# A change to a kernel

A Trainium2 kernel in raw Bass. Each change is traced through the code before it is run; then its result is given, and at the end why.

## The inputs

From the reference program:

~~~python
kernel_name = 'mk_adj_resnorm_d2_adj_r2_fb0e44'
_drawn_inputs = setup_inputs
def setup_inputs(seed: int=0):
    np.random.seed(seed)
    _w = jnp.asarray
    def _rec_inputs():
        import jax
        import jax.numpy as jnp
        _gk = jax.random.key(seed)
        x = -0.0002928 + 1 * jax.random.normal(jax.random.fold_in(_gk, 1), (32, 256, 256), jnp.float32)
        _w = (1.0 + jnp.arange(256, dtype=jnp.float32)) ** (-0.5)
        _w = _w / _w.mean()
        _pij = jnp.clip(0.015625 * _w[:, None] * _w[None, :], 0.0, 1.0)
        _a = jax.random.uniform(jax.random.fold_in(_gk, 2), (32, 256, 256)) < _pij
        _a = jnp.logical_or(_a, jnp.swapaxes(_a, -1, -2))
        _a = jnp.logical_or(_a, jnp.eye(256, dtype=bool))
        _af = _a.astype(jnp.float32)
        _af = _af * jax.random.uniform(jax.random.fold_in(_gk, 3), (32, 256, 256), jnp.float32, 0.05, 1)
        adj = _af
        return (x, adj)
    x, adj = _rec_inputs()
    def _L0_gnn_setup():
        import jax, jax.numpy as jnp
        import numpy as np
        B, N, DIN, DOUT, K = (4, 1024, 256, 256, 3)
        key = jax.random.key(seed)
        ks = jax.random.split(key, 8)
        X = jax.random.normal(ks[0], (B, N, DIN), dtype=jnp.float32)
        A = jax.random.uniform(ks[1], (B, N, N), dtype=jnp.float32)
        Wv = jax.random.normal(ks[2], (DIN, DOUT), dtype=jnp.float32) * 0.02
        bv = jax.random.normal(ks[3], (DOUT,), dtype=jnp.float32) * 0.02
        aw = jax.random.normal(ks[4], (2 * DOUT, 1), dtype=jnp.float32) * 0.05
        ab = jax.random.normal(ks[5], (1,), dtype=jnp.float32) * 0.05
        Wk = jax.random.normal(ks[6], (K, DIN, DOUT), dtype=jnp.float32) * 0.02
        bk = jax.random.normal(ks[7], (K, DOUT), dtype=jnp.float32) * 0.02
        return {'X': X, 'A': A, 'Wv': Wv, 'bv': bv, 'aw': aw, 'ab': ab, 'Wk': Wk, 'bk': bk}
    _L0_gnn_all = _L0_gnn_setup()
    _L0_gnn_in = {k: v for k, v in _L0_gnn_all.items() if k in ('Wv', 'bv', 'aw', 'ab', 'Wk', 'bk')}
    del _L0_gnn_all
    def _L1_gnn_setup():
        import jax, jax.numpy as jnp
        import numpy as np
        EPS = 1e-06
        key = jax.random.key(seed)
        k1, k2, k3 = jax.random.split(key, 3)
        B, N, F, O = (8, 2048, 256, 256)
        x = jax.random.normal(k1, (B, N, F), dtype=jnp.float32)
        adj = jax.random.uniform(k2, (B, N, N), dtype=jnp.float32)
        W = jax.random.normal(k3, (O, 2 * F), dtype=jnp.float32) * (1.0 / np.sqrt(2 * F))
        return {'x': x, 'adj': adj, 'W': W}
    _L1_gnn_all = _L1_gnn_setup()
    _L1_gnn_in = {k: v for k, v in _L1_gnn_all.items() if k in ('W',)}
    del _L1_gnn_all
    return {'x': x, 'adj': adj, 'L0_gnn_Wv': _L0_gnn_in['Wv'], 'L0_gnn_bv': _L0_gnn_in['bv'], 'L0_gnn_aw': _L0_gnn_in['aw'], 'L0_gnn_ab': _L0_gnn_in['ab'], 'L0_gnn_Wk': _L0_gnn_in['Wk'], 'L0_gnn_bk': _L0_gnn_in['bk'], 'L1_gnn_W': _L1_gnn_in['W']}
def setup_inputs(seed=0):
    import zlib
    import numpy as np
    out = dict(_drawn_inputs(seed))
    spreads = {}
    factors = {'L0_gnn_Wv': 3.249, 'L0_gnn_bv': 8.0, 'L0_gnn_aw': 3.373}
    for name, (base, spread) in spreads.items():
        noise = np.random.default_rng([zlib.crc32(name.encode()), seed]).standard_normal(out[name].shape)
        drawn = base * np.exp(spread * noise) if base else spread * noise
        out[name] = jnp.asarray(drawn.astype(out[name].dtype))
    for name, factor in factors.items():
        out[name] = (out[name] * factor).astype(out[name].dtype)
    return out
~~~

## The kernel

This version passes the check below. Parts that the changes do not touch are left out, as marked.

~~~python
import concourse.bass as bass
from concourse import mybir
from contextlib import ExitStack
def build(nc, x_in, adj_in, wv_in, bv_in, aw_in, ab_in, wk_in, bk_in, w1_in, out):
    f32, f32r = mybir.dt.float32, mybir.dt.float32r
    ALU, ACT, AX = mybir.AluOpType, mybir.ActivationFunctionType, mybir.AxisListType
    GRAPHS, N, D = x_in.shape
    P = 128
    NB = N // P
    DB = D // P
    LN_EPS, SUM_EPS, DEG_EPS, SLOPE = 1e-5, 1e-12, 1e-6, 0.2
    COLS = 4
    SJ, SI, SI_SLOPED = 0, 1, 2
    TILE = 32
    UNROLL = 4
    TILED = 2
    LAST = GRAPHS - 1
    FIRST_LOOPED = 2
    LOOPED = (GRAPHS - 2 - FIRST_LOOPED) // UNROLL * UNROLL
    AFTER = range(FIRST_LOOPED + LOOPED, LAST)
    CLOCK_TRANSPOSES = 8, 8, 4
    x_rows = x_in.rearrange("g (b p) d -> g p b d", p=P)
# ... lines 23 to 25 left out
    def here(base, c):
        return not isinstance(base, int) or 0 <= c < GRAPHS
    def done(base, c):
        return base + (c + 1)
    def done_tiled(base, c):
        return base + (c - TILED + 1)
    def landed_tiles(base, c):
        return landed(base, c - TILED, P // TILE)
    def done_block(base, c, b):
        return base * NB + (c * NB + b + 1)
    def landed(base, c, transfers=1):
        return base * (8 * transfers) + 16 * transfers * (c // 2 + 1)
    ctx = ExitStack()
    with ctx:
        def sb(name, shape, dt=f32):
            return ctx.enter_context(nc.sbuf_tensor(name, shape, dt))
        def sem(name):
            return ctx.enter_context(nc.semaphore(name))
# ... lines 44 to 47 left out
        xt_hi, xt_lo = sb("xt_hi", [P, 2, DB, N], f32r), sb("xt_lo", [P, 2, DB, N], f32r)
        u_hi, u_lo = sb("u_hi", [P, 2, NB, D], f32r), sb("u_lo", [P, 2, NB, D], f32r)
        v_hi, v_lo = sb("v_hi", [P, NB, D], f32r), sb("v_lo", [P, NB, D], f32r)
        tt_hi, tt_lo = sb("tt_hi", [P, NB, N], f32r), sb("tt_lo", [P, NB, N], f32r)
        bt_hi, bt_lo = sb("bt_hi", [P, 2, NB, N], f32r), sb("bt_lo", [P, 2, NB, N], f32r)
# ... lines 53 to 56 left out
        badj = sb("badj", [P, NB, N])
# ... lines 58 to 61 left out
        scores = sb("scores", [P, NB, COLS])
# ... lines 63 to 68 left out
        w2_hi, w2_lo = sb("w2_hi", [P, DB, D + COLS], f32r), sb("w2_lo", [P, DB, D + COLS], f32r)
        w10_hi, w10_lo = sb("w10_hi", [P, DB, 2 * D], f32r), sb("w10_lo", [P, DB, 2 * D], f32r)
        wax_hi, wax_lo = sb("wax_hi", [P, DB, 2 * D], f32r), sb("wax_lo", [P, DB, 2 * D], f32r)
        wk = sb("wk", [P, 3, DB, D])
# ... lines 73 to 77 left out
        w2s = sb("w2s", [P, DB, COLS])
        score_scratch = sb("score_scratch", [P, 6, D])
        const_parts, score_const = sb("const_parts", [P, 3]), sb("score_const", [P, COLS])
        minus_half, minus_one, ln_eps = sb("minus_half", [P, NB]), sb("minus_one", [P, NB]), sb("ln_eps", [P, NB])
        ident = sb("ident", [P, P])
        def bank(name, shape):
            return ctx.enter_context(nc.psum_tensor(name, shape, f32))
        u_ps = bank("u_ps", [P, 2, 512])
        vh_ps = bank("vh_ps", [P, 2, 512])
        go_ps = bank("go_ps", [P, 2, 512])
        ta_ps = bank("ta_ps", [P, 2, 256])
        tb_ps = bank("tb_ps", [P, 2, 256])
        sj_ps = u_ps[:, :, 384:512]
        v_ps, h_ps = vh_ps[:, :, 0:D], vh_ps[:, :, D:2 * D]
        g_ps, o_ps = go_ps[:, :, 0:D], go_ps[:, :, D:2 * D]
# ... lines 93 to 97 left out
        s_wk = [sem(f"s_wk{i}") for i in range(3)]
        s_wcat, s_wv, s_const_in, s_bk = sem("s_wcat"), sem("s_wv"), sem("s_const_in"), sem("s_bk")
        s_ident0, s_ident, s_half = sem("s_ident0"), sem("s_ident"), sem("s_half")
        s_wt = sem("s_wt")
        s_whi, s_wlo = sem("s_whi"), sem("s_wlo")
        W2, W2_COLS, W1, W0, WX, WA = range(1, 7)
        s_cols, s_parts, s_const = sem("s_cols"), sem("s_parts"), sem("s_const")
        s_bias01, s_bias = sem("s_bias01"), sem("s_bias")
        p_u, p_sj, p_tt, p_bt = sem("p_u"), sem("p_sj"), sem("p_tt"), sem("p_bt")
        p_v, p_h, p_x1t, p_g, p_o = sem("p_v"), sem("p_h"), sem("p_x1t"), sem("p_g"), sem("p_o")
        a_xt, a_u, a_tt, a_bt = sem("a_xt"), sem("a_u"), sem("a_tt"), sem("a_bt")
        a_v, a_x1t, a_g, a_exp, a_deg = sem("a_v"), sem("a_x1t"), sem("a_g"), sem("a_exp"), sem("a_deg")
        p_xt, v_xt, xt_split = sem("p_xt"), sem("v_xt"), sem("xt_split")
        v_u, v_tt, v_bt = sem("v_u"), sem("v_tt"), sem("v_bt")
        v_v, v_x1t, v_g = sem("v_v"), sem("v_x1t"), sem("v_g")
        v_degc, v_deg = sem("v_degc"), sem("v_deg")
        v_alpha, v_sum, v_inv, v_exp = sem("v_alpha"), sem("v_sum"), sem("v_inv"), sem("v_exp")
        v_hb, v_y1, v_mv1 = sem("v_hb"), sem("v_y1"), sem("v_mv1")
        v_y2, v_mv2 = sem("v_y2"), sem("v_mv2")
        g_t, g_badj, g_x1, g_res = sem("g_t"), sem("g_badj"), sem("g_x1"), sem("g_res")
        g_scales, v_x1, v_res = sem("g_scales"), sem("v_x1"), sem("v_res")
        block = ctx.enter_context(nc.Block())
        @block.sync
        def _(sp):
            def load_x(base, c):
                if here(base, c):
                    if here(base, c - 2):
                        sp.wait_ge(v_y1, done(base, c - 2))
                    sp.dma_start(x[:, c % 2], x_rows[base + c]).then_inc(s_x[c % 2], 16)
            def load_tiles(base, c):
                if here(base, c):
                    if here(base, c - 2 - TILED):
                        sp.wait_ge(v_xt, done_tiled(base, c - 2))
                    for t in range(P // TILE):
                        sp.dma_start(xs[t * TILE:(t + 1) * TILE, c % 2], x_tiles[base + c, t]).then_inc(s_xs[c % 2], 16)
            def load_adj(base, c):
                if not here(base, c):
                    return
                if here(base, c - 2):
                    sp.wait_ge(v_alpha, done(base, c - 2))
                    sp.wait_ge(g_badj, done(base, c - 2))
                sp.dma_start(adj[:, c % 2], adj_rows[base + c]).then_inc(s_adj[c % 2], 16)
            def store(base, c):
                if here(base, c):
                    sp.wait_ge(g_res, done(base, c))
                    sp.dma_start(out_rows[base + c], res[:, c % 2]).then_inc(s_res[c % 2], 16)
            def iteration(base, k):
                load_tiles(base, k + 2)
                load_adj(base, k + 2)
                load_x(base, k + 1)
                store(base, k - 2)
            def load_wk(i):
                sp.dma_start(wk[:, i], wk_in[i].rearrange("(b p) d -> p b d", p=P)).then_inc(s_wk[i], 16)
            load_x(0, 0)
            load_wk(2)
            load_adj(0, 0)
            load_x(0, 1)
            sp.dma_start(bv[:], bv_in.rearrange("(one d) -> one d", one=1).broadcast_to([P, D])).then_inc(s_const_in, 16)
            sp.dma_start(ab[:], ab_in.rearrange("(one d) -> one d", one=1).broadcast_to([P, 1])).then_inc(s_const_in, 16)
            load_wk(1)
            load_wk(0)
            sp.dma_start(wcat[:], w1_in.rearrange("(b p) f -> p b f", p=P)).then_inc(s_wcat, 16)
            load_adj(0, 1)
            sp.dma_start(bk[:], bk_in.rearrange("(one k) d -> one k d", one=1).broadcast_to([P, 3, D])).then_inc(s_bk, 16)
            load_tiles(0, 2)
            load_adj(0, 2)
            iteration(0, 1)
            with sp.Fori(0, LOOPED // UNROLL) as group:
# ... lines 166 to 177 left out
        def _(gp):
# ... lines 179 to 186 left out
            def row_scales(layer, mv):
                nc.gpsimd.tensor_tensor(ln_var[:, layer], mv[:, :, 1], ln_eps[:], ALU.add)
                nc.gpsimd.tensor_tensor(ln_shift[:, layer], mv[:, :, 0], minus_one[:], ALU.mult)
                gp.drain()
                nc.gpsimd.tensor_tensor(ln_rstd[:, layer], ln_var[:, layer], minus_half[:], ALU.pow)
                gp.drain()
                return nc.gpsimd.tensor_tensor(ln_shift[:, layer], ln_shift[:, layer], ln_rstd[:, layer], ALU.mult)
# ... lines 194 to 200 left out
            def normalise_block0(nth, src, dst, finished):
                row_scales(0, mv1).then_inc(g_scales, 1)
                gp.wait_ge(g_scales, nth)
                nc.gpsimd.tensor_scalar(dst[:, 0], src[:, 0], ln_rstd[:, 0, 0:1], ln_shift[:, 0, 0:1],
                                        ALU.mult, ALU.add).then_inc(finished, 1)
            def split_xt(base, c):
                if here(base, c):
                    gp.wait_ge(a_xt, done(base, c))
                    nc.gpsimd.tensor_tensor(xt_lo[:, c % 2], xt[:], xt_hi[:, c % 2].bitcast(f32),
                                            ALU.subtract).then_inc(xt_split, 1)
            def scale_t(base, c):
                if here(base, c):
                    gp.wait_ge(v_inv, done(base, c))
                    nc.gpsimd.tensor_tensor(trans[:], trans[:], row_inv[:, :, None].broadcast_to([P, NB, N]),
                                            ALU.mult).then_inc(g_t, 1)
            def make_b(base, c):
                if here(base, c):
                    gp.wait_ge(v_deg, done(base, c))
                    if here(base, c - 1):
                        gp.wait_ge(p_bt, done(base, c - 1))
                    nc.gpsimd.tensor_tensor(badj[:], adj[:, c % 2],
                                            deg_inv[:, :, None].broadcast_to([P, NB, N]), ALU.mult).then_inc(g_badj, 1)
            def normalise_first(base, c):
                gp.wait_ge(v_mv1, done(base, c))
                normalise(0, mv1, y1[:], x1[:, c % 2], g_x1)
            def normalise_second(base, c):
                if here(base, c):
                    gp.wait_ge(v_mv2, done(base, c))
                    if here(base, c - 2):
                        gp.wait_ge(s_res[c % 2], landed(base, c - 2))
                    normalise(1, mv2, y2[:], res[:, c % 2], g_res)
            def iteration(base, k):
                make_b(base, k)
                normalise_second(base, k - 2)
                split_xt(base, k + 2)
                scale_t(base, k + 1)
                normalise_first(base, k)
            make_b(0, 0)
            scale_t(0, 0)
            split_xt(0, 2)
            scale_t(0, 1)
            normalise_first(0, 0)
            iteration(0, 1)
            with gp.Fori(0, LOOPED // UNROLL) as group:
                for k in range(FIRST_LOOPED, FIRST_LOOPED + UNROLL):
                    iteration(group * UNROLL, k)
# ... lines 247 to 249 left out
            normalise_second(0, LAST - 2)
            gp.wait_ge(v_mv1, done(0, LAST))
            normalise_block0(1, y1[:], x1[:, LAST % 2], g_x1)
            normalise_second(0, LAST - 1)
# ... lines 254 to 257 left out
        def _(act):
            def high(dst, src, finished):
                nc.scalar.activation(dst, src, ACT.Copy).then_inc(finished, 1)
            act.dma_start(wv[:], wv_in.rearrange("(b p) d -> p b d", p=P)).then_inc(s_wv, 16)
            act.dma_start(aw[:], aw_in.rearrange("(h d) one -> one h d", d=D).broadcast_to([P, 2, D])).then_inc(s_wv, 16)
            def exponentials(base, c):
                if not here(base, c):
                    return
                act.wait_ge(p_sj, done(base, c))
                for b in range(NB):
                    nc.scalar.activation(steep[:, b].rearrange("p (j q) -> p j q", q=P), sj_ps, ACT.Exp,
                                         bias=scores[:, b, SI:SI + 1])
                    last = nc.scalar.activation(gentle[:, b].rearrange("p (j q) -> p j q", q=P), sj_ps, ACT.Exp,
                                                bias=scores[:, b, SI_SLOPED:SI_SLOPED + 1], scale=SLOPE)
                last.then_inc(a_exp, 1)
            def degrees(base, c):
                if here(base, c):
                    act.wait_ge(s_adj[c % 2], landed(base, c))
                    for b in range(NB):
                        last = nc.scalar.activation(deg_scratch[:, b], adj[:, c % 2, b], ACT.Copy,
                                                    accum_out=deg[:, b:b + 1])
                    last.then_inc(a_deg, 1)
            def high_xt(base, c):
                if here(base, c):
                    act.wait_ge(v_xt, done_tiled(base, c))
                    high(xt_hi[:, c % 2], xt[:], a_xt)
            def high_u(base, c):
                if here(base, c):
                    act.wait_ge(p_u, done(base, c))
                    high(u_hi[:, c % 2], u_ps[:, :, 0:D], a_u)
            def high_t(base, c):
                act.wait_ge(p_tt, done(base, c))
                high(tt_hi[:], tb_ps[:], a_tt)
            def high_v(base, c):
                act.wait_ge(p_v, done(base, c))
                high(v_hi[:], v_ps, a_v)
            def high_b(base, c):
                act.wait_ge(p_bt, done(base, c))
                high(bt_hi[:, c % 2], tb_ps[:], a_bt)
            def high_x1(base, c):
                act.wait_ge(p_x1t, done(base, c))
                high(x1t_hi[:], ta_ps[:], a_x1t)
            def high_g(base, c, g_bank=g_ps):
                for b in range(NB):
                    act.wait_ge(p_g, done_block(base, c, b))
                    high(g_hi[:, b], g_bank[:, b], a_g)
            def iteration(base, k):
                high_t(base, k)
                if k != 1:
                    high_u(base, k + 1)
                high_x1(base, k - 1)
                high_v(base, k)
                high_b(base, k)
                exponentials(base, k + 1)
                high_xt(base, k + 2)
                high_g(base, k - 1)
                degrees(base, k + 1)
            def high_first_xt(c):
                act.wait_ge(p_xt, done(0, c))
                high(xt_hi[:, c], tb_ps[:], a_xt)
            high_first_xt(0)
            act.wait_ge(s_wk[2], 16)
            high(w2_hi[:, :, 0:D], wk[:, 2], s_whi)
            act.wait_ge(s_cols, 1)
            high(w2_hi[:, :, D:D + COLS], w2s[:], s_whi)
            high_first_xt(1)
            degrees(0, 0)
            high_u(0, 0)
            act.wait_ge(s_wk[1], 16)
            high(w10_hi[:, :, 0:D], wk[:, 1], s_whi)
            act.wait_ge(s_wk[0], 16)
            high(w10_hi[:, :, D:2 * D], wk[:, 0], s_whi)
            exponentials(0, 0)
            high_b(0, 0)
            high_u(0, 1)
            high_t(0, 0)
            high_xt(0, 2)
            exponentials(0, 1)
            high_v(0, 0)
            act.wait_ge(s_wt, 1)
            high(wax_hi[:, :, D:2 * D], g_ps, s_whi)
            high(wax_hi[:, :, 0:D], o_ps, s_whi)
            high_u(0, 2)
            act.wait_ge(v_deg, done(0, 0))
            degrees(0, 1)
            iteration(0, 1)
            with act.Fori(0, LOOPED // UNROLL) as group:
                for k in range(FIRST_LOOPED, FIRST_LOOPED + UNROLL):
                    iteration(group * UNROLL, k)
# ... lines 347 to 360 left out
        def _(dve):
            def low(dst, src, hi, finished):
                nc.vector.tensor_tensor(dst, src, hi.bitcast(f32), ALU.subtract).then_inc(finished, 1)
            def score_columns():
                nc.vector.memset(w2s[:], 0.0).then_inc(s_parts, 1)
                nc.vector.memset(score_const[:], 0.0).then_inc(s_parts, 1)
                dve.wait_ge(s_parts, 2)
                dve.wait_ge(s_wv, 16 * 2)
                for b in range(DB):
                    for col in (SJ, SI):
                        nc.vector.scalar_tensor_tensor(score_scratch[:, 2 * b + col], wv[:, b], 1.0, aw[:, col],
                                                       ALU.mult, ALU.mult,
                                                       accum_out=w2s[:, b, col:col + 1]).then_inc(s_parts, 1)
                dve.wait_ge(s_parts, 2 + 4)
                nc.vector.tensor_scalar(w2s[:, :, SI_SLOPED], w2s[:, :, SI], SLOPE, None, ALU.mult).then_inc(s_cols, 1)
            def score_constant():
                dve.wait_ge(s_const_in, 16 * 2)
                for col in (SJ, SI):
                    nc.vector.scalar_tensor_tensor(score_scratch[:, 4 + col], bv[:], 1.0, aw[:, col], ALU.mult,
                                                   ALU.mult, accum_out=const_parts[:, col:col + 1]).then_inc(s_parts, 1)
                dve.wait_ge(s_parts, 2 + 6)
                nc.vector.scalar_tensor_tensor(score_const[:, SI:SI + 1], const_parts[:, 0:1], ab[:],
                                               const_parts[:, 1:2], ALU.add, ALU.add).then_inc(s_const, 1)
                dve.wait_ge(s_const, 1)
                nc.vector.tensor_scalar(score_const[:, SI_SLOPED:SI_SLOPED + 1], score_const[:, SI:SI + 1], SLOPE,
                                        None, ALU.mult).then_inc(s_const, 1)
                dve.wait_ge(s_const, 2)
            def summed_biases():
                dve.wait_ge(s_bk, 16)
                nc.vector.tensor_tensor(bias01[:], bk[:, 0], bk[:, 1], ALU.add).then_inc(s_bias01, 1)
                dve.wait_ge(s_bias01, 1)
                nc.vector.tensor_tensor(bias[:], bias01[:], bk[:, 2], ALU.add).then_inc(s_bias, 1)
                dve.wait_ge(s_bias, 1)
            def degrees(base, c):
                if here(base, c):
                    if here(base, c - 1):
                        dve.wait_ge(g_badj, done(base, c - 1))
                    dve.wait_ge(a_deg, done(base, c))
                    nc.vector.tensor_scalar(deg_inv[:], deg[:], DEG_EPS, None, ALU.max).then_inc(v_degc, 1)
                    dve.wait_ge(v_degc, done(base, c))
                    nc.vector.reciprocal(deg_inv[:], deg_inv[:]).then_inc(v_deg, 1)
            def split_u(base, c):
                if here(base, c):
                    dve.wait_ge(a_u, done(base, c))
                    nc.vector.tensor_tensor(scores[:], u_ps[:, :, D:D + COLS],
                                            score_const[:, None, :].broadcast_to([P, NB, COLS]), ALU.add)
                    low(u_lo[:, c % 2], u_ps[:, :, 0:D], u_hi[:, c % 2], v_u)
            def transpose_x(base, c):
                if here(base, c):
                    if here(base, c - 1 - TILED):
                        dve.wait_ge(xt_split, done(base, c - 1))
                    dve.wait_ge(s_xs[c % 2], landed_tiles(base, c))
                    nc.vector.transpose(xt[:].rearrange("p d n -> p (d n)"),
                                        xs[:, c % 2].rearrange("p d q b -> p (d q b)")).then_inc(v_xt, 1)
            def larger_exponential(base, c):
                if here(base, c):
                    dve.wait_ge(a_exp, done(base, c))
                    nc.vector.tensor_tensor(steep[:], steep[:], gentle[:], ALU.max).then_inc(v_exp, 1)
            def edge_weights(base, c):
                if here(base, c):
                    dve.wait_ge(v_exp, done(base, c))
                    dve.wait_ge(s_adj[c % 2], landed(base, c))
                    for b in range(NB):
                        last = nc.vector.scalar_tensor_tensor(trans[:, b], adj[:, c % 2, b], 1.0, steep[:, b],
                                                              ALU.mult, ALU.mult, accum_out=row_sum[:, b:b + 1])
                    last.then_inc(v_alpha, 1)
            def row_inverse(base, c):
                if here(base, c):
                    dve.wait_ge(v_alpha, done(base, c))
                    nc.vector.tensor_scalar(row_inv[:], row_sum[:], SUM_EPS, None, ALU.add).then_inc(v_sum, 1)
                    dve.wait_ge(v_sum, done(base, c))
                    nc.vector.reciprocal(row_inv[:], row_inv[:]).then_inc(v_inv, 1)
            def statistics(base, c, y, written, bn, mv, finished):
# ... lines 434 to 439 left out
                last.then_inc(finished, 1)
            def low_t(base, c):
                dve.wait_ge(a_tt, done(base, c))
                low(tt_lo[:], tb_ps[:], tt_hi[:], v_tt)
            def low_v(base, c):
                dve.wait_ge(a_v, done(base, c))
                low(v_lo[:], v_ps, v_hi[:], v_v)
            def low_b(base, c):
                dve.wait_ge(a_bt, done(base, c))
                low(bt_lo[:, c % 2], tb_ps[:], bt_hi[:, c % 2], v_bt)
            def low_x1(base, c):
                dve.wait_ge(a_x1t, done(base, c))
                low(x1t_lo[:], ta_ps[:], x1t_hi[:], v_x1t)
            def low_g(base, c, g_bank=g_ps):
                for b in range(NB):
                    dve.wait_ge(a_g, done_block(base, c, b))
                    low(g_lo[:, b], g_bank[:, b], g_hi[:, b], v_g)
            def add_bias(base, c):
                dve.wait_ge(p_h, done(base, c))
                nc.vector.tensor_tensor(y1[:], h_ps, bias[:, None, :].broadcast_to([P, NB, D]),
                                        ALU.add).then_inc(v_hb, 1)
            def add_x(base, c):
                dve.wait_ge(v_hb, done(base, c))
                dve.wait_ge(s_x[c % 2], landed(base, c))
                nc.vector.scalar_tensor_tensor(y1[:], y1[:], 0.0, x[:, c % 2], ALU.max, ALU.add).then_inc(v_y1, 1)
                statistics(base, c, y1[:], v_y1, bn1[:], mv1[:], v_mv1)
            def add_x1(base, c):
                if here(base, c):
                    dve.wait_ge(p_o, done(base, c))
                    if here(base, c - 1):
                        dve.wait_ge(g_res, done(base, c - 1))
                    nc.vector.scalar_tensor_tensor(y2[:], o_ps, 0.0, x1[:, c % 2], ALU.max, ALU.add).then_inc(v_y2, 1)
                    statistics(base, c, y2[:], v_y2, bn2[:], mv2[:], v_mv2)
            def iteration(base, k):
                degrees(base, k)
                add_x1(base, k - 2)
                low_t(base, k)
                if k != 1:
                    split_u(base, k + 1)
                low_x1(base, k - 1)
                low_v(base, k)
                low_b(base, k)
                transpose_x(base, k + 2)
                larger_exponential(base, k + 1)
                low_g(base, k - 1)
                edge_weights(base, k + 1)
                add_bias(base, k)
                row_inverse(base, k + 1)
                add_x(base, k)
            def low_first_xt(c):
                dve.wait_ge(a_xt, done(0, c))
                low(xt_lo[:, c], tb_ps[:], xt_hi[:, c], xt_split)
            low_first_xt(0)
            score_columns()
            dve.wait_ge(s_whi, W2)
            low(w2_lo[:, :, 0:D], wk[:, 2], w2_hi[:, :, 0:D], s_wlo)
            dve.wait_ge(s_whi, W2_COLS)
            low(w2_lo[:, :, D:D + COLS], w2s[:], w2_hi[:, :, D:D + COLS], s_wlo)
            low_first_xt(1)
            score_constant()
            degrees(0, 0)
            split_u(0, 0)
            dve.wait_ge(s_whi, W1)
            low(w10_lo[:, :, 0:D], wk[:, 1], w10_hi[:, :, 0:D], s_wlo)
            dve.wait_ge(s_whi, W0)
            low(w10_lo[:, :, D:2 * D], wk[:, 0], w10_hi[:, :, D:2 * D], s_wlo)
            larger_exponential(0, 0)
            edge_weights(0, 0)
            row_inverse(0, 0)
            low_b(0, 0)
            transpose_x(0, 2)
            split_u(0, 1)
            low_t(0, 0)
            summed_biases()
            larger_exponential(0, 1)
            low_v(0, 0)
            edge_weights(0, 1)
            row_inverse(0, 1)
            dve.wait_ge(s_whi, WA)
            low(wax_lo[:, :, D:2 * D], g_ps, wax_hi[:, :, D:2 * D], s_wlo)
            low(wax_lo[:, :, 0:D], o_ps, wax_hi[:, :, 0:D], s_wlo)
            split_u(0, 2)
            add_bias(0, 0)
            add_x(0, 0)
            iteration(0, 1)
            with dve.Fori(0, LOOPED // UNROLL) as group:
                for k in range(FIRST_LOOPED, FIRST_LOOPED + UNROLL):
                    iteration(group * UNROLL, k)
            for k in AFTER:
                iteration(0, k)
            def last_statistics(written):
                for b in range(NB):
                    dve.wait_ge(written, done(0, LAST) + b)
                    nc.vector.bn_stats(bn1[:, b], y1[:, b])
                dve.drain()
                for b in range(NB):
                    last = nc.vector.bn_aggr(mv1[:, b], bn1[:, b])
                last.then_inc(v_mv1, 1)
            def normalise_block1(nth, dst, finished):
                dve.wait_ge(g_scales, nth)
                nc.vector.tensor_scalar(dst[:, 1], y1[:, 1], ln_rstd[:, 0, 1:2], ln_shift[:, 0, 1:2],
                                        ALU.mult, ALU.add).then_inc(finished, 1)
            degrees(0, LAST)
            low_t(0, LAST)
            add_x1(0, LAST - 2)
            low_v(0, LAST)
            low_x1(0, LAST - 1)
            low_b(0, LAST)
            for b in range(NB):
                dve.wait_ge(p_h, done(0, LAST) + b)
                nc.vector.tensor_tensor(y1[:, b], h_ps[:, b], bias[:], ALU.add).then_inc(v_hb, 1)
            dve.wait_ge(s_x[LAST % 2], landed(0, LAST))
            for b in range(NB):
                dve.wait_ge(v_hb, done(0, LAST) + b)
                nc.vector.scalar_tensor_tensor(y1[:, b], y1[:, b], 0.0, x[:, LAST % 2, b], ALU.max,
                                               ALU.add).then_inc(v_y1, 1)
            last_statistics(v_y1)
            low_g(0, LAST - 1)
            normalise_block1(1, x1[:, LAST % 2], v_x1)
            for b, bank_of in enumerate((ta_ps, tb_ps)):
                dve.wait_ge(a_x1t, done(0, LAST) + b)
# ... lines 561 to 573 left out
        def _(pe):
            def product(dst, left, right, b, first, depth=range(2)):
                left_hi, left_lo = left
                right_hi, right_lo = right
                rows = slice(b * P, (b + 1) * P)
                for lh, rh in ((left_hi, right_lo), (left_lo, right_hi), (left_hi, right_hi)):
                    for kb in depth:
                        last = nc.tensor.matmul(dst, lh[:, kb, rows], rh[:, kb], start=first, stop=True,
                                                skip_group_check=True)
                        first = False
                return last
            def transposed(dst, src):
                for c in range(2):
                    for r in range(2):
                        last = nc.tensor.transpose(dst[:, c, r * P:(r + 1) * P], src[:, r, c * P:(c + 1) * P],
                                                   ident[:])
                return last
            def keep_clock(times):
                for _ in range(times):
                    nc.tensor.transpose(ta_ps[:, 0, 0:P], ident[:], ident[:])
            def u_product(base, c):
                if here(base, c):
                    pe.wait_ge(xt_split, done(base, c))
                    if here(base, c - 1):
                        pe.wait_ge(a_exp, done(base, c - 1))
                    for b in range(NB):
                        last = product(u_ps[:, b, 0:D + COLS], (xt_hi[:, c % 2], xt_lo[:, c % 2]), (w2_hi, w2_lo), b,
                                       True)
                    last.then_inc(p_u, 1)
            def broadcast_sj(base, c):
                if here(base, c):
                    pe.wait_ge(v_u, done(base, c))
                    for b in range(NB):
                        last = nc.tensor.transpose(sj_ps[:, b], scores[:, b, SJ:SJ + 1].broadcast_to([P, P]), ident[:])
                    last.then_inc(p_sj, 1)
            def transpose_b(base, c):
                if here(base, c):
                    pe.wait_ge(g_badj, done(base, c))
                    transposed(tb_ps, badj).then_inc(p_bt, 1)
            def transpose_t(base, c):
                if here(base, c):
                    pe.wait_ge(g_t, done(base, c))
                    if here(base, c - 1):
                        pe.wait_ge(v_bt, done(base, c - 1))
                    transposed(tb_ps, trans).then_inc(p_tt, 1)
            def vh_product(base, c, t_between=True):
                if here(base, c - 1):
                    pe.wait_ge(v_hb, done(base, c - 1))
                for b in range(NB):
                    product(vh_ps[:, b], (xt_hi[:, c % 2], xt_lo[:, c % 2]), (w10_hi, w10_lo), b, True)
                    if b == 0 and t_between:
                        transpose_t(base, c)
            def tu_product(base, c):
                pe.wait_ge(v_tt, done(base, c))
                for b in range(NB):
                    last = product(v_ps[:, b], (tt_hi, tt_lo), (u_hi[:, c % 2], u_lo[:, c % 2]), b, False)
                last.then_inc(p_v, 1)
            def tv_product(base, c):
                pe.wait_ge(v_v, done(base, c))
                for b in range(NB):
                    last = product(h_ps[:, b], (tt_hi, tt_lo), (v_hi, v_lo), b, False)
                last.then_inc(p_h, 1)
            def transpose_x1(base, c):
                pe.wait_ge(g_x1, done(base, c))
                transposed(ta_ps, x1[:, c % 2]).then_inc(p_x1t, 1)
            def go_product(base, c):
                if here(base, c - 1):
                    pe.wait_ge(v_y2, done(base, c - 1))
                pe.wait_ge(v_x1t, done(base, c))
                for b in range(NB):
                    product(go_ps[:, b], (x1t_hi, x1t_lo), (wax_hi, wax_lo), b, True).then_inc(p_g, 1)
            def bg_product(base, c):
                pe.wait_ge(v_g, done_block(base, c, NB - 1))
                for b in range(NB):
                    last = product(o_ps[:, b], (bt_hi[:, c % 2], bt_lo[:, c % 2]), (g_hi, g_lo), b, False)
                last.then_inc(p_o, 1)
            def iteration(base, k):
                vh_product(base, k)
                if k != 1:
                    u_product(base, k + 1)
                transpose_x1(base, k - 1)
                tu_product(base, k)
                broadcast_sj(base, k + 1)
                transpose_b(base, k)
                go_product(base, k - 1)
                tv_product(base, k)
                bg_product(base, k - 1)
            pe.wait_ge(s_ident, 1)
            keep_clock(CLOCK_TRANSPOSES[0])
            pe.wait_ge(s_x[0], 16)
            transposed(tb_ps, x[:, 0]).then_inc(p_xt, 1)
            keep_clock(CLOCK_TRANSPOSES[1])
            pe.wait_ge(xt_split, done(0, 0))
            pe.wait_ge(s_x[1], 16)
            transposed(tb_ps, x[:, 1]).then_inc(p_xt, 1)
            keep_clock(CLOCK_TRANSPOSES[2])
            pe.wait_ge(s_wlo, W2_COLS)
            u_product(0, 0)
            broadcast_sj(0, 0)
            pe.wait_ge(xt_split, done(0, 1))
            transpose_b(0, 0)
            pe.wait_ge(s_wlo, W0)
            vh_product(0, 0, t_between=False)
            u_product(0, 1)
            pe.wait_ge(v_bt, done(0, 0))
            transpose_t(0, 0)
            pe.wait_ge(s_wcat, 16)
            transposed(g_ps, wcat[:, :, 0:D])
            transposed(o_ps, wcat[:, :, D:2 * D]).then_inc(s_wt, 1)
            broadcast_sj(0, 1)
            tu_product(0, 0)
            u_product(0, 2)
            tv_product(0, 0)
            pe.wait_ge(s_wlo, WA)
            iteration(0, 1)
            with pe.Fori(0, LOOPED // UNROLL) as group:
                for k in range(FIRST_LOOPED, FIRST_LOOPED + UNROLL):
                    iteration(group * UNROLL, k)
# ... lines 692 to 697 left out
            for b in range(NB):
                product(h_ps[:, b], (tt_hi, tt_lo), (v_hi, v_lo), b, False).then_inc(p_h, 1)
            transpose_b(0, LAST)
            go_product(0, LAST - 1)
            bg_product(0, LAST - 1)
            keep_clock(CLOCK_TRANSPOSES[2])
            pe.wait_ge(g_x1, done(0, LAST))
            pe.wait_ge(v_x1, 1)
            pe.wait_ge(v_bt, done(0, LAST))
            for b, bank_of in enumerate((ta_ps, tb_ps)):
                for r in range(NB):
                    last = nc.tensor.transpose(bank_of[:, b, r * P:(r + 1) * P],
                                               x1[:, LAST % 2, r, b * P:(b + 1) * P], ident[:])
                last.then_inc(p_x1t, 1)
            pe.wait_ge(v_hb, done(0, LAST) + NB - 1)
            for kb in range(DB):
                pe.wait_ge(v_x1t, done(0, LAST) + kb)
                for b in range(NB):
# ... lines 716 to 727 left out
_INS = ["x", "adj", "L0_gnn_Wv", "L0_gnn_bv", "L0_gnn_aw", "L0_gnn_ab", "L0_gnn_Wk", "L0_gnn_bk", "L1_gnn_W"]
def kernel(**inputs):
# ... lines 730 to 734 left out
    for name in _INS:
        a = np.ascontiguousarray(inputs[name])
        arrays[f"in_{name}"] = a
        args.append(nc.dram_tensor(f"in_{name}", a.shape, mybir.dt.from_np(a.dtype), kind="ExternalInput").ap())
    out = nc.dram_tensor("result", arrays["in_x"].shape, mybir.dt.float32, kind="ExternalOutput").ap()
# ... lines 740 to 743 left out
~~~

## The check

Each version is built for the chip and then run in the instruction-level simulator with its race detector on. The run must end, and the outputs must be finite and agree with the reference within bounds. A version can fail by a data race, a semaphore race, a deadlock, NaN or inf, wrong values, a read of memory that it has not written, or a refusal by the build. The simulator fills memory that was never written with NaN and refuses most reads of bytes that still belong to an earlier tile.

## Change 1, to the kernel above

~~~diff
--- before.py
+++ after.py
@@ -99,8 +99,9 @@
         s_wcat, s_wv, s_const_in, s_bk = sem("s_wcat"), sem("s_wv"), sem("s_const_in"), sem("s_bk")
         s_ident0, s_ident, s_half = sem("s_ident0"), sem("s_ident"), sem("s_half")
         s_wt = sem("s_wt")
-        s_whi, s_wlo = sem("s_whi"), sem("s_wlo")
+        a_w = sem("a_w")
         W2, W2_COLS, W1, W0, WX, WA = range(1, 7)
+        g_w, v_w = sem("g_w"), sem("v_w")
         s_cols, s_parts, s_const = sem("s_cols"), sem("s_parts"), sem("s_const")
         s_bias01, s_bias = sem("s_bias01"), sem("s_bias")
         p_u, p_sj, p_tt, p_bt = sem("p_u"), sem("p_sj"), sem("p_tt"), sem("p_bt")
@@ -112,6 +113,8 @@
         v_v, v_x1t, v_g = sem("v_v"), sem("v_x1t"), sem("v_g")
         v_degc, v_deg = sem("v_degc"), sem("v_deg")
         v_alpha, v_sum, v_inv, v_exp = sem("v_alpha"), sem("v_sum"), sem("v_inv"), sem("v_exp")
+        p_vh0 = sem("p_vh0")
+        v_scores = sem("v_scores")
         v_hb, v_y1, v_mv1 = sem("v_hb"), sem("v_y1"), sem("v_mv1")
         v_y2, v_mv2 = sem("v_y2"), sem("v_mv2")
         g_t, g_badj, g_x1, g_res = sem("g_t"), sem("g_badj"), sem("g_x1"), sem("g_res")
@@ -150,16 +153,16 @@
                 sp.dma_start(wk[:, i], wk_in[i].rearrange("(b p) d -> p b d", p=P)).then_inc(s_wk[i], 16)
             load_x(0, 0)
             load_wk(2)
-            load_adj(0, 0)
             load_x(0, 1)
             sp.dma_start(bv[:], bv_in.rearrange("(one d) -> one d", one=1).broadcast_to([P, D])).then_inc(s_const_in, 16)
             sp.dma_start(ab[:], ab_in.rearrange("(one d) -> one d", one=1).broadcast_to([P, 1])).then_inc(s_const_in, 16)
             load_wk(1)
             load_wk(0)
+            load_adj(0, 0)
+            load_tiles(0, 2)
             sp.dma_start(wcat[:], w1_in.rearrange("(b p) f -> p b f", p=P)).then_inc(s_wcat, 16)
             load_adj(0, 1)
             sp.dma_start(bk[:], bk_in.rearrange("(one k) d -> one k d", one=1).broadcast_to([P, 3, D])).then_inc(s_bk, 16)
-            load_tiles(0, 2)
             load_adj(0, 2)
             iteration(0, 1)
             with sp.Fori(0, LOOPED // UNROLL) as group:
@@ -235,12 +238,20 @@
                 split_xt(base, k + 2)
                 scale_t(base, k + 1)
                 normalise_first(base, k)
+            for nth, lo, hi, part in ((W2, w2_lo, w2_hi, 2), (W1, w10_lo[:, :, 0:D], w10_hi[:, :, 0:D], 1),
+                                      (W0, w10_lo[:, :, D:2 * D], w10_hi[:, :, D:2 * D], 0)):
+                gp.wait_ge(a_w, nth)
+                nc.gpsimd.tensor_tensor(lo[:, :, 0:D], wk[:, part], hi[:, :, 0:D].bitcast(f32),
+                                        ALU.subtract).then_inc(g_w, 1)
             make_b(0, 0)
             scale_t(0, 0)
             split_xt(0, 2)
             scale_t(0, 1)
+            make_b(0, 1)
             normalise_first(0, 0)
-            iteration(0, 1)
+            split_xt(0, 3)
+            scale_t(0, 2)
+            normalise_first(0, 1)
             with gp.Fori(0, LOOPED // UNROLL) as group:
                 for k in range(FIRST_LOOPED, FIRST_LOOPED + UNROLL):
                     iteration(group * UNROLL, k)
@@ -291,9 +302,9 @@
             def high_v(base, c):
                 act.wait_ge(p_v, done(base, c))
                 high(v_hi[:], v_ps, a_v)
-            def high_b(base, c):
+            def high_b(base, c, b_bank=tb_ps):
                 act.wait_ge(p_bt, done(base, c))
-                high(bt_hi[:, c % 2], tb_ps[:], a_bt)
+                high(bt_hi[:, c % 2], b_bank[:], a_bt)
             def high_x1(base, c):
                 act.wait_ge(p_x1t, done(base, c))
                 high(x1t_hi[:], ta_ps[:], a_x1t)
@@ -303,44 +314,50 @@
                     high(g_hi[:, b], g_bank[:, b], a_g)
             def iteration(base, k):
                 high_t(base, k)
-                if k != 1:
-                    high_u(base, k + 1)
+                high_u(base, k + 1)
                 high_x1(base, k - 1)
                 high_v(base, k)
                 high_b(base, k)
                 exponentials(base, k + 1)
+                high_g(base, k - 1)
                 high_xt(base, k + 2)
-                high_g(base, k - 1)
                 degrees(base, k + 1)
             def high_first_xt(c):
                 act.wait_ge(p_xt, done(0, c))
                 high(xt_hi[:, c], tb_ps[:], a_xt)
             high_first_xt(0)
             act.wait_ge(s_wk[2], 16)
-            high(w2_hi[:, :, 0:D], wk[:, 2], s_whi)
+            high(w2_hi[:, :, 0:D], wk[:, 2], a_w)
             act.wait_ge(s_cols, 1)
-            high(w2_hi[:, :, D:D + COLS], w2s[:], s_whi)
+            high(w2_hi[:, :, D:D + COLS], w2s[:], a_w)
             high_first_xt(1)
+            for half, part in enumerate((1, 0)):
+                act.wait_ge(s_wk[part], 16)
+                high(w10_hi[:, :, half * D:(half + 1) * D], wk[:, part], a_w)
+            exponentials(0, 0)
+            high_u(0, 0)
             degrees(0, 0)
-            high_u(0, 0)
-            act.wait_ge(s_wk[1], 16)
-            high(w10_hi[:, :, 0:D], wk[:, 1], s_whi)
-            act.wait_ge(s_wk[0], 16)
-            high(w10_hi[:, :, D:2 * D], wk[:, 0], s_whi)
-            exponentials(0, 0)
-            high_b(0, 0)
             high_u(0, 1)
+            exponentials(0, 1)
             high_t(0, 0)
+            act.wait_ge(p_vh0, 1)
             high_xt(0, 2)
-            exponentials(0, 1)
+            high_b(0, 0, ta_ps)
+            act.wait_ge(v_deg, done(0, 0))
+            degrees(0, 1)
             high_v(0, 0)
             act.wait_ge(s_wt, 1)
-            high(wax_hi[:, :, D:2 * D], g_ps, s_whi)
-            high(wax_hi[:, :, 0:D], o_ps, s_whi)
+            high(wax_hi[:, :, D:2 * D], g_ps, a_w)
+            high(wax_hi[:, :, 0:D], o_ps, a_w)
             high_u(0, 2)
-            act.wait_ge(v_deg, done(0, 0))
-            degrees(0, 1)
-            iteration(0, 1)
+            high_t(0, 1)
+            high_v(0, 1)
+            high_b(0, 1)
+            high_x1(0, 0)
+            exponentials(0, 2)
+            high_g(0, 0)
+            high_xt(0, 3)
+            degrees(0, 2)
             with act.Fori(0, LOOPED // UNROLL) as group:
                 for k in range(FIRST_LOOPED, FIRST_LOOPED + UNROLL):
                     iteration(group * UNROLL, k)
@@ -399,11 +416,13 @@
                     nc.vector.tensor_scalar(deg_inv[:], deg[:], DEG_EPS, None, ALU.max).then_inc(v_degc, 1)
                     dve.wait_ge(v_degc, done(base, c))
                     nc.vector.reciprocal(deg_inv[:], deg_inv[:]).then_inc(v_deg, 1)
+            def score_sums():
+                return nc.vector.tensor_tensor(scores[:], u_ps[:, :, D:D + COLS],
+                                               score_const[:, None, :].broadcast_to([P, NB, COLS]), ALU.add)
             def split_u(base, c):
                 if here(base, c):
                     dve.wait_ge(a_u, done(base, c))
-                    nc.vector.tensor_tensor(scores[:], u_ps[:, :, D:D + COLS],
-                                            score_const[:, None, :].broadcast_to([P, NB, COLS]), ALU.add)
+                    score_sums()
                     low(u_lo[:, c % 2], u_ps[:, :, 0:D], u_hi[:, c % 2], v_u)
             def transpose_x(base, c):
                 if here(base, c):
@@ -444,9 +463,9 @@
             def low_v(base, c):
                 dve.wait_ge(a_v, done(base, c))
                 low(v_lo[:], v_ps, v_hi[:], v_v)
-            def low_b(base, c):
+            def low_b(base, c, b_bank=tb_ps):
                 dve.wait_ge(a_bt, done(base, c))
-                low(bt_lo[:, c % 2], tb_ps[:], bt_hi[:, c % 2], v_bt)
+                low(bt_lo[:, c % 2], b_bank[:], bt_hi[:, c % 2], v_bt)
             def low_x1(base, c):
                 dve.wait_ge(a_x1t, done(base, c))
                 low(x1t_lo[:], ta_ps[:], x1t_hi[:], v_x1t)
@@ -474,8 +493,7 @@
                 degrees(base, k)
                 add_x1(base, k - 2)
                 low_t(base, k)
-                if k != 1:
-                    split_u(base, k + 1)
+                split_u(base, k + 1)
                 low_x1(base, k - 1)
                 low_v(base, k)
                 low_b(base, k)
@@ -491,37 +509,45 @@
                 low(xt_lo[:, c], tb_ps[:], xt_hi[:, c], xt_split)
             low_first_xt(0)
             score_columns()
-            dve.wait_ge(s_whi, W2)
-            low(w2_lo[:, :, 0:D], wk[:, 2], w2_hi[:, :, 0:D], s_wlo)
-            dve.wait_ge(s_whi, W2_COLS)
-            low(w2_lo[:, :, D:D + COLS], w2s[:], w2_hi[:, :, D:D + COLS], s_wlo)
+            dve.wait_ge(a_w, W2_COLS)
+            low(w2_lo[:, :, D:D + COLS], w2s[:], w2_hi[:, :, D:D + COLS], v_w)
+            score_constant()
             low_first_xt(1)
-            score_constant()
-            degrees(0, 0)
-            split_u(0, 0)
-            dve.wait_ge(s_whi, W1)
-            low(w10_lo[:, :, 0:D], wk[:, 1], w10_hi[:, :, 0:D], s_wlo)
-            dve.wait_ge(s_whi, W0)
-            low(w10_lo[:, :, D:2 * D], wk[:, 0], w10_hi[:, :, D:2 * D], s_wlo)
+            dve.wait_ge(p_u, done(0, 0))
+            score_sums().then_inc(v_scores, 1)
             larger_exponential(0, 0)
             edge_weights(0, 0)
             row_inverse(0, 0)
-            low_b(0, 0)
+            dve.wait_ge(a_u, done(0, 0))
+            low(u_lo[:, 0], u_ps[:, :, 0:D], u_hi[:, 0], v_u)
+            degrees(0, 0)
+            split_u(0, 1)
             transpose_x(0, 2)
-            split_u(0, 1)
+            larger_exponential(0, 1)
             low_t(0, 0)
-            summed_biases()
-            larger_exponential(0, 1)
-            low_v(0, 0)
             edge_weights(0, 1)
             row_inverse(0, 1)
-            dve.wait_ge(s_whi, WA)
-            low(wax_lo[:, :, D:2 * D], g_ps, wax_hi[:, :, D:2 * D], s_wlo)
-            low(wax_lo[:, :, 0:D], o_ps, wax_hi[:, :, 0:D], s_wlo)
+            low_b(0, 0, ta_ps)
+            summed_biases()
+            low_v(0, 0)
+            degrees(0, 1)
+            dve.wait_ge(a_w, WA)
+            low(wax_lo[:, :, D:2 * D], g_ps, wax_hi[:, :, D:2 * D], v_w)
+            add_bias(0, 0)
+            low(wax_lo[:, :, 0:D], o_ps, wax_hi[:, :, 0:D], v_w)
             split_u(0, 2)
-            add_bias(0, 0)
             add_x(0, 0)
-            iteration(0, 1)
+            low_t(0, 1)
+            low_v(0, 1)
+            low_b(0, 1)
+            low_x1(0, 0)
+            transpose_x(0, 3)
+            larger_exponential(0, 2)
+            low_g(0, 0)
+            edge_weights(0, 2)
+            add_bias(0, 1)
+            row_inverse(0, 2)
+            add_x(0, 1)
             with dve.Fori(0, LOOPED // UNROLL) as group:
                 for k in range(FIRST_LOOPED, FIRST_LOOPED + UNROLL):
                     iteration(group * UNROLL, k)
@@ -544,7 +570,6 @@
             add_x1(0, LAST - 2)
             low_v(0, LAST)
             low_x1(0, LAST - 1)
-            low_b(0, LAST)
             for b in range(NB):
                 dve.wait_ge(p_h, done(0, LAST) + b)
                 nc.vector.tensor_tensor(y1[:, b], h_ps[:, b], bias[:], ALU.add).then_inc(v_hb, 1)
@@ -554,6 +579,7 @@
                 nc.vector.scalar_tensor_tensor(y1[:, b], y1[:, b], 0.0, x[:, LAST % 2, b], ALU.max,
                                                ALU.add).then_inc(v_y1, 1)
             last_statistics(v_y1)
+            low_b(0, LAST)
             low_g(0, LAST - 1)
             normalise_block1(1, x1[:, LAST % 2], v_x1)
             for b, bank_of in enumerate((ta_ps, tb_ps)):
@@ -602,26 +628,29 @@
                     last.then_inc(p_u, 1)
             def broadcast_sj(base, c):
                 if here(base, c):
-                    pe.wait_ge(v_u, done(base, c))
+                    if c == 0 and isinstance(base, int):
+                        pe.wait_ge(v_scores, 1)
+                    else:
+                        pe.wait_ge(v_u, done(base, c))
                     for b in range(NB):
                         last = nc.tensor.transpose(sj_ps[:, b], scores[:, b, SJ:SJ + 1].broadcast_to([P, P]), ident[:])
                     last.then_inc(p_sj, 1)
-            def transpose_b(base, c):
+            def transpose_b(base, c, b_bank=tb_ps):
                 if here(base, c):
                     pe.wait_ge(g_badj, done(base, c))
-                    transposed(tb_ps, badj).then_inc(p_bt, 1)
+                    transposed(b_bank, badj).then_inc(p_bt, 1)
             def transpose_t(base, c):
                 if here(base, c):
                     pe.wait_ge(g_t, done(base, c))
                     if here(base, c - 1):
                         pe.wait_ge(v_bt, done(base, c - 1))
                     transposed(tb_ps, trans).then_inc(p_tt, 1)
-            def vh_product(base, c, t_between=True):
+            def vh_product(base, c):
                 if here(base, c - 1):
                     pe.wait_ge(v_hb, done(base, c - 1))
                 for b in range(NB):
                     product(vh_ps[:, b], (xt_hi[:, c % 2], xt_lo[:, c % 2]), (w10_hi, w10_lo), b, True)
-                    if b == 0 and t_between:
+                    if b == 0:
                         transpose_t(base, c)
             def tu_product(base, c):
                 pe.wait_ge(v_tt, done(base, c))
@@ -649,8 +678,7 @@
                 last.then_inc(p_o, 1)
             def iteration(base, k):
                 vh_product(base, k)
-                if k != 1:
-                    u_product(base, k + 1)
+                u_product(base, k + 1)
                 transpose_x1(base, k - 1)
                 tu_product(base, k)
                 broadcast_sj(base, k + 1)
@@ -667,25 +695,32 @@
             pe.wait_ge(s_x[1], 16)
             transposed(tb_ps, x[:, 1]).then_inc(p_xt, 1)
             keep_clock(CLOCK_TRANSPOSES[2])
-            pe.wait_ge(s_wlo, W2_COLS)
+            pe.wait_ge(g_w, 1)
+            pe.wait_ge(v_w, 1)
             u_product(0, 0)
             broadcast_sj(0, 0)
-            pe.wait_ge(xt_split, done(0, 1))
-            transpose_b(0, 0)
-            pe.wait_ge(s_wlo, W0)
-            vh_product(0, 0, t_between=False)
             u_product(0, 1)
-            pe.wait_ge(v_bt, done(0, 0))
+            pe.wait_ge(g_w, 3)
+            product(vh_ps[:, 0], (xt_hi[:, 0], xt_lo[:, 0]), (w10_hi, w10_lo), 0, True)
+            broadcast_sj(0, 1)
             transpose_t(0, 0)
+            product(vh_ps[:, 1], (xt_hi[:, 0], xt_lo[:, 0]), (w10_hi, w10_lo), 1, True).then_inc(p_vh0, 1)
+            transpose_b(0, 0, ta_ps)
             pe.wait_ge(s_wcat, 16)
             transposed(g_ps, wcat[:, :, 0:D])
             transposed(o_ps, wcat[:, :, D:2 * D]).then_inc(s_wt, 1)
-            broadcast_sj(0, 1)
             tu_product(0, 0)
             u_product(0, 2)
             tv_product(0, 0)
-            pe.wait_ge(s_wlo, WA)
-            iteration(0, 1)
+            vh_product(0, 1)
+            tu_product(0, 1)
+            broadcast_sj(0, 2)
+            transpose_b(0, 1)
+            transpose_x1(0, 0)
+            tv_product(0, 1)
+            pe.wait_ge(v_w, 3)
+            go_product(0, 0)
+            bg_product(0, 0)
             with pe.Fori(0, LOOPED // UNROLL) as group:
                 for k in range(FIRST_LOOPED, FIRST_LOOPED + UNROLL):
                     iteration(group * UNROLL, k)
@@ -699,8 +734,6 @@
                 product(h_ps[:, b], (tt_hi, tt_lo), (v_hi, v_lo), b, False).then_inc(p_h, 1)
             transpose_b(0, LAST)
             go_product(0, LAST - 1)
-            bg_product(0, LAST - 1)
-            keep_clock(CLOCK_TRANSPOSES[2])
             pe.wait_ge(g_x1, done(0, LAST))
             pe.wait_ge(v_x1, 1)
             pe.wait_ge(v_bt, done(0, LAST))
@@ -709,6 +742,7 @@
                     last = nc.tensor.transpose(bank_of[:, b, r * P:(r + 1) * P],
                                                x1[:, LAST % 2, r, b * P:(b + 1) * P], ident[:])
                 last.then_inc(p_x1t, 1)
+            bg_product(0, LAST - 1)
             pe.wait_ge(v_hb, done(0, LAST) + NB - 1)
             for kb in range(DB):
                 pe.wait_ge(v_x1t, done(0, LAST) + kb)
~~~

### Trace

1. The hunks, in the diff's order.
- Semaphores: `s_whi`/`s_wlo` become `a_w`, `g_w`, `v_w`; `p_vh0` and `v_scores` are new.
- SP: `load_adj(0, 0)` moves later, `load_tiles(0, 2)` earlier.
- Pool: a loop writes the D columns of `w2_lo` and all of `w10_lo`. `iteration(0, 1)` is unrolled, with `make_b(0, 1)` earlier.
- ACT: `high_b` takes a bank. `high_g` goes before `high_xt`. In the prologue, `exponentials(0, 0)` now precedes `high_u(0, 0)`.
- DVE: `score_sums` is split out of `split_u`, `low_b` takes a bank, the prologue is reordered, and the tail `low_b` moves.
- PE: `broadcast_sj(0, 0)` waits on `v_scores`. The prologue is reordered, `transpose_b(0, 0)` goes to `ta_ps`, and `bg_product(0, LAST - 1)` moves in the tail.

2. Weight semaphores. Only ACT raises `a_w`: D columns of `w2_hi` 1, its score columns 2, the `w10_hi` halves 3 and 4, the `wax_hi` halves 5 and 6. Pool waits 1, 3, 4; DVE waits 2 and 6. Only Pool raises `g_w`, to 3. DVE raises `v_w` to 1 for the columns and to 3 after both `wax_lo` halves. PE waits `g_w` 1 and `v_w` 1 before `u_product(0, 0)`, `g_w` 3 before the first w10 product, and `v_w` 3 before `go_product(0, 0)`. Each name has one incrementing engine, and every `*_lo` part is written before its reader. The new Pool operands `wk`, `w2_hi`, `w10_hi` are all SBUF, so the PSUM ban on GpSimd is respected.

3. SP order. `load_tiles(0, 2)` has no wait, since `here(0, -2)` is false. `load_adj(0, 0)` precedes `load_adj(0, 1)` on the other slot. No wait on SP precedes these loads, so nothing sticks there.

4. Scores of graph 0. DVE waits `p_u` 1, then `score_sums().then_inc(v_scores, 1)` reads `u_ps[:, :, 256:260]`. PE waits `v_scores` 1 before transposing into `sj_ps`, columns 384:512 of the same banks. ACT is waiting for `p_sj` 1 in `exponentials(0, 0)`. So DVE read, PE write and ACT read follow one another. `score_constant()` ended with `dve.wait_ge(s_const, 2)`, so its operand is complete.

5. Next on PE comes `u_product(0, 1)`, directly after `broadcast_sj(0, 0)`. It overwrites `u_ps[:, b, 0:260]` for both b. Question: have the readers of graph 0's product finished? There are two, ACT `high(u_hi[:, 0], u_ps[:, :, 0:D], a_u)` and DVE `low(u_lo[:, 0], u_ps[:, :, 0:D], u_hi[:, 0], v_u)`.
 PE waits inside `u_product(0, 1)` are `xt_split` ≥ 2 and `a_exp` ≥ 1.
 `xt_split` 2 comes from `low_first_xt(1)`, which DVE issues before `p_u` is even waited on. It says nothing about graph 0's readers.
 `a_exp` 1 comes from `last.then_inc(a_exp, 1)` in `exponentials(0, 0)`. In the new ACT order `high_u(0, 0)` stands after that call, so `a_exp` 1 does not cover it.

6. Could an earlier PE wait cover it? In the old text `broadcast_sj(0, 0)` waited `v_u` ≥ 1, which followed `a_u` 1 and the DVE low pass. The new branch `if c == 0 and isinstance(base, int): pe.wait_ge(v_scores, 1)` drops exactly that wait. `g_w` 3 is waited only after `u_product(0, 1)`, and it concerns Pool. The first PE wait on `v_u` is in `broadcast_sj(0, 1)`, also later. No path from `a_u` 1 or `v_u` 1 reaches the PE before the write.

7. Timing by hand. When the last exponential of graph 0 completes, `a_exp` becomes 1. ACT proceeds to `high_u(0, 0)`, whose `p_u` wait is already met, and streams 512 elements per partition out of both `u_ps` banks. PE is released by the same increment and starts matmuls with `start=True` into bank 0. DVE meanwhile performs `larger_exponential(0, 0)`, `edge_weights(0, 0)` and `row_inverse(0, 0)`, and only then waits `a_u` 1 and reads `u_ps`. The PE write therefore overlaps the ACT read, and the DVE low read is equally unordered against it. The Trainium skill's PSUM page says a TensorE write beside a ScalarE or VectorE access of one bank and quadrant is a collision error and is not arbitrated. Here the very bytes overlap as well.

8. Is a deadlock reached before that? ACT needs `p_sj` 1, which needs `v_scores` 1, which needs `p_u` 1, which needs `g_w` 1, `v_w` 1 and `xt_split` 1. Pool's first new wait is `a_w` 1, from ACT before any of these. DVE's `low_first_xt(1)` needs `a_xt` 2 from `high_first_xt(1)`, which follows `p_xt` 2. PE issues that after `xt_split` 1. The chain completes, so the race site is reached.

9. Remaining prologue. `broadcast_sj(0, 1)` waits `v_u` 2, raised by the explicit low pass and `split_u(0, 1)`. So `u_product(0, 2)` is ordered after graph 1's reads. `high_xt(0, 2)` overwrites `xt_hi[:, 0]` after `p_vh0` 1, which follows the last w10 product of graph 0. `ta_ps`, written by `transpose_b(0, 0, ta_ps)`, is reused by `transpose_x1(0, 0)`. Between them `transpose_t(0, 1)` waits `v_bt` 1, which follows the ACT and DVE reads.
 `make_b(0, 1)` waits `v_deg` 2 and `p_bt` 1. `degrees(0, 1)` on DVE waits `g_badj` 1 and `a_deg` 2, both raised earlier. `tv_product(0, 0)` results are read by `add_bias(0, 0)` before `vh_product(0, 1)`, which waits `v_hb` 1. `transpose_x(0, 3)` waits `xt_split` 3 from Pool.

10. Tail. DVE issues `low_b(0, LAST)` before `low_g`. PE waits `v_bt` for LAST before writing `tb_ps`, and `bg_product` waits `v_g` for its operands. Parts of the ACT and PE tail are left out (also of `kernel`, `statistics` and `normalise`), so nothing further is claimed about them.

11. Weighing. The one fault found is the unordered overwrite of `u_ps` by `u_product(0, 1)` against `high_u(0, 0)` and the following DVE low pass. It is present on every schedule, since no semaphore path joins them, and it occurs early in the prologue. Wrong `u_hi`/`u_lo` values would follow, but the race detector should meet the conflicting accesses first. The forecast is a data race on `u_ps`.

Verdict before the run: it fails with a data race (chance of passing: 4 in 100).

### Result

The version failed with a data race.

~~~text
PsumBankConflict: PSUM bank conflict (core 0): PE WRITE(u_ps) and the earlier Activation READ(u_ps) both use PSUM bank 0, partitions 0-31, and nothing orders them: the earlier instruction is Activation instruction #13 and engine PE is only synchronized with Activation instructions through #12.
Prior Instruction I-528 : ACT Activation wait:S[p_u]>=1 out=[dt.float32r@u_hi_set:[[1024, 128], [1, 512]]] in=[dt.float32@u_ps_set:[[1024, 128], [512, 2], [1, 256]], 0, 1, 0] func=ActivationFunctionType.Copy  update:S[a_u]++1
Current Instruction I-1342 :  PE Matmult wait:S[a_exp]>=1 out=[dt.float32@u_ps_set:[[1024, 128], [1, 260]]] in=[dt.float32r@w2_lo_set:[[520, 128], [1, 260]], dt.float32r@xt_hi_set+512:[[1024, 128], [1, 128]]] start_tensor_calc=True stop_tensor_calc=True tile_size=(128, 128) tile_position=(0, 0) 
~~~

## Trying a fix

Step 5 found this: I-528 is `high_u(0, 0)`, ACT #13; I-1342 is the first matmul of `u_product(0, 1)`, whose `a_exp` 1 reaches only #12. PE must wait for `v_u` 1, which follows `a_u` 1 and the DVE read; `v_scores` stays.

~~~diff
--- before.py
+++ after.py
@@ -700,4 +700,5 @@
             u_product(0, 0)
             broadcast_sj(0, 0)
+            pe.wait_ge(v_u, done(0, 0))
             u_product(0, 1)
             pe.wait_ge(g_w, 3)
~~~

`v_u` 1 is raised by the DVE low pass after `a_u` 1, so both readers finish before the overwrite. That chain needs only `p_u` 1 and `p_sj` 1 from PE, already issued, plus loads, so no cycle forms. The second `v_u` increment needs `p_u` 2, after the wait. `u_product(0, 2)` already follows `v_u` 2. The remaining risk is a second fault, most likely in the moved tail beside left-out lines. Chance of passing: 87 in 100.

The patched version passed the check.

The pass confirms the added order, within the simulator; the patched version was not run on a chip. The patch cures the fault. It gives up overlap: PE, with the first w10 product queued behind, now also waits through `edge_weights(0, 0)` and `row_inverse(0, 0)`. "needs only `p_u` 1 and `p_sj` 1 from PE" is false: DVE first passes `low_first_xt(1)`, which needs `p_xt` 2, also issued. A wait inside `u_product` for `v_u` of the graph before would give the same order (not run).

## Why change 1 failed

The deciding rule is on the Trainium skill's PSUM page: two engines on one bank and quadrant need a semaphore between them. The chip does not arbitrate; it reports a collision, and colliding reads mostly return wrong data. Before the change the `v_u` wait in `broadcast_sj(0, 0)` protected both reads. The increment that releases PE comes just before the first read starts, so an overlap on a chip is likely (not run).

The trace in hindsight. The forecast of the trace was right. Steps 5 and 6 decided it, and their finding holds: the first found the uncovered reads, the second ruled out the other waits and named the lost one. Step 5's count of two readers is one short: `score_sums`, treated in step 4, also reads graph 0's product, and the PE wait on `v_scores` 1 already orders that read. Step 7 also names the DVE low pass as unordered; the message does not name that pair, but the code shows it, and the wait in the patched version orders it too. Step 8's claim that the chain completes is borne out, since the checker reached the matmul. The failing run did not test the closures in steps 9 and 10. The patched version passed with those hunks in place, the moved tail included, though no run tested one of them alone.

To carry over. When a wait is swapped for an earlier signal, or a call moves past the increment that used to cover it, list every earlier ScalarE or VectorE access to the PSUM bank and check that the next TensorE write to the same quadrants is still ordered after each one.
